# A change to a kernel

A Trainium2 kernel in raw Bass for eight cores. Each change is traced through the code before it is run; then its result is given, and at the end why.

## The inputs

From the reference program:

~~~python
kernel_name = 'mk_prb_d1_jaxref_1024_7a2002'
def setup_inputs(seed: int = 0):
    np.random.seed(seed)
    _w = jnp.asarray
    def _L0_attn_setup():
        import jax, jax.numpy as jnp
        import numpy as np
        B, T, D = (4, 2048, 1024)
        H, DK = (8, 64)
        EPS = 1e-06
        def _xavier(key, shape):
            fan_in, fan_out = (shape[1], shape[0])
            lim = float(np.sqrt(6.0 / (fan_in + fan_out)))
            return jax.random.uniform(key, shape, jnp.float32, -lim, lim)
        def _phi(u):
            return jax.nn.elu(u) + 1.0
        key = jax.random.key(seed)
        ks = jax.random.split(key, 7)
        x = jax.random.normal(ks[0], (B, T, D), jnp.float32)
        W_Q = _xavier(ks[1], (H * DK, D))
        W_K = _xavier(ks[2], (H * DK, D))
        W_V = _xavier(ks[3], (H * DK, D))
        W_g_w = _xavier(ks[4], (H * DK, D))
        W_g_b = jax.random.normal(ks[5], (H * DK,), jnp.float32) * 0.02
        W_O = _xavier(ks[6], (D, H * DK))
        decay_log = jnp.zeros((H,), jnp.float32)
        return {'x': x, 'W_Q': W_Q, 'W_K': W_K, 'W_V': W_V, 'W_g_w': W_g_w, 'W_g_b': W_g_b, 'W_O': W_O, 'decay_log': decay_log}
    _L0_attn_in = _L0_attn_setup()
    def _L0_ffn_setup():
        import jax, jax.numpy as jnp
        import numpy as np
        B, S, D, O, E, R = (8, 2048, 1024, 1024, 8, 4)
        TOP_K = 2
        SCALING = 4.0 / 4.0
        key = jax.random.key(seed)
        k0, k1, k2, k3, k4 = jax.random.split(key, 5)
        hidden_states = jax.random.normal(k0, (B, S, D), dtype=jnp.float32)
        W_lin = jax.random.normal(k1, (O, D), dtype=jnp.float32) * 0.02
        b_lin = jnp.zeros((O,), dtype=jnp.float32)
        gate_w = jax.random.normal(k2, (E, D), dtype=jnp.float32) * 0.02
        left = jax.random.normal(k3, (E, D, R), dtype=jnp.float32) * 0.02
        right = jax.random.normal(k4, (E, R, O), dtype=jnp.float32) * 0.02
        return {'hidden_states': hidden_states, 'W_lin': W_lin, 'b_lin': b_lin, 'gate_w': gate_w, 'left': left, 'right': right}
    _L0_ffn_in = _L0_ffn_setup()
    _d = {
        "L0_attn_x": _L0_attn_in["x"],
        "L0_attn_W_Q": _L0_attn_in["W_Q"],
        "L0_attn_W_K": _L0_attn_in["W_K"],
        "L0_attn_W_V": _L0_attn_in["W_V"],
        "L0_attn_W_g_w": _L0_attn_in["W_g_w"],
        "L0_attn_W_g_b": _L0_attn_in["W_g_b"],
        "L0_attn_W_O": _L0_attn_in["W_O"],
        "L0_attn_decay_log": _L0_attn_in["decay_log"],
        "L0_ffn_W_lin": _L0_ffn_in["W_lin"],
        "L0_ffn_b_lin": _L0_ffn_in["b_lin"],
        "L0_ffn_gate_w": _L0_ffn_in["gate_w"],
        "L0_ffn_left": _L0_ffn_in["left"],
        "L0_ffn_right": _L0_ffn_in["right"],
    }
    _x0 = _d["L0_attn_x"]
    _d["L0_attn_x"] = jax.random.normal(jax.random.fold_in(jax.random.key(seed), 1), (8, 2048, 1024), dtype=_x0.dtype)
    del _x0
    return _d
~~~

## The kernel

This version passes the check below.

~~~python
import numpy as np
import ml_dtypes
import concourse.bass as bass
import concourse.mybir as mybir
from concourse.bass_utils import run_bass_kernel_spmd
F32 = mybir.dt.float32
BF16 = mybir.dt.bfloat16
AF = mybir.ActivationFunctionType
ALU = mybir.AluOpType
AXX = mybir.AxisListType.X
T, D, H, DK = 2048, 1024, 8, 64
FH = H * DK
NCH = T // 128
NB = NCH // 4
KCH = D // 128
E, R = 8, 4
ER = E * R
LG = ER + E
NEG = -1.0e30
XR = 6
VR = 10
YR = 4
RR = 3
LAG = 2
XD = 12
def build_core():
    nc = bass.Bass("TRN2", target_bir_lowering=False)
    TE, VE, SE, SY, GP = nc.tensor, nc.vector, nc.scalar, nc.sync, nc.gpsimd
    def din(name, shape, dt=F32):
        return nc.dram_tensor(name, shape, dt, kind="ExternalInput").ap()
    x_d = din("x", [T, D])
    wq_d = din("wq", [128, KCH * FH])
    wk_d = din("wk", [128, KCH * FH])
    wv_d = din("wv", [128, KCH * FH])
    wg_d = din("wg", [128, KCH * FH])
    wo_d = din("wo", [128, 4 * D])
    wlin_d = din("wlin", [128, KCH * D])
    lg_d = din("lg", [128, KCH * LG])
    right_d = din("right", [ER, D])
    blin_d = din("blin", [1, D])
    ident_d = din("ident", [128, 128], BF16)
    small_d = din("small", [128, 19])
    cmat_d = din("cmat", [128, 384])
    out_d = nc.dram_tensor("out", [T, D], F32, kind="ExternalOutput").ap()
    A = nc.alloc_sbuf_tensor
    x_sb = A("x_sb", [128, XR * D], F32)
    xnfm = A("xnfm", [128, KCH * T], BF16)
    wq_sb = A("wq_sb", [128, KCH * FH], BF16)
    wk_sb = A("wk_sb", [128, KCH * FH], BF16)
    wv_sb = A("wv_sb", [128, KCH * FH], BF16)
    wg_sb = A("wg_sb", [128, KCH * FH], BF16)
    wo_sb = A("wo_sb", [128, 4 * D], BF16)
    wlin_sb = A("wlin_sb", [128, KCH * D], BF16)
    lg_sb = A("lg_sb", [128, KCH * LG], BF16)
    right_sb = A("right_sb", [128, 512], BF16)
    lo_s = A("lo_s", [128, 512], BF16)
    qfm = A("qfm", [128, 2 * 2048], BF16)
    kfm = A("kfm", [128, 2 * 2048], BF16)
    vtm = A("vtm", [128, VR * 520], BF16)
    th_g = A("th_g", [128, 2 * 2048], F32)
    ro_sb = A("ro_sb", [128, RR * D], F32)
    xn_tm = A("xn_tm", [128, 2 * D], BF16)
    A_sb = A("A_sb", [128, 1024], BF16)
    masks = A("masks", [128, 1024], BF16)
    dpq = A("dpq", [128, 512], BF16)
    dpk = A("dpk", [128, 512], BF16)
    qt_sb = A("qt_sb", [128, 2 * 512], BF16)
    ktr_sb = A("ktr_sb", [128, 2 * 2048], BF16)
    ktm_sb = A("ktm_sb", [128, 512], BF16)
    e_sb = A("e_sb", [128, 2 * 512], BF16)
    tg_sb = A("tg_sb", [128, 4 * LG], F32)
    ygtm = A("ygtm", [128, 512], BF16)
    ygfm = A("ygfm", [128, YR * 512], BF16)
    S_sb = A("S_sb", [128, 260], F32)
    SG_sb = A("SG_sb", [128, 260], F32)
    gC = A("gC", [128, 260], F32)
    S_blk = A("S_blk", [128, 4 * 130], BF16)
    thtm = A("thtm", [128, 4 * 128], BF16)
    thr = A("thr", [128, 2 * 512], BF16)
    ident = A("ident_s", [128, 128], BF16)
    small = A("small_s", [128, 19], F32)
    cmat = th_g[:, 0:384]
    mtmp = th_g[:, 2048:3072]
    bl32 = th_g[:, 3072:4096]
    nlg = A("nlg", [128, 12], F32)
    gc4 = A("gc4", [128, 4], F32)
    dk8a = A("dk8a", [128, 8], F32)
    dk8 = A("dk8", [128, 8], F32)
    gb_h = A("gb_h", [128, 4], F32)
    one_c = A("one_c", [128, 1], F32)
    dum = A("dum", [128, 1], F32)
    mhalf = A("mhalf", [128, 1], F32)
    bn6 = A("bn6", [128, 12], F32)
    mv = A("mv", [128, 2 * NCH], F32)
    ve = A("ve", [128, NCH], F32)
    nm = A("nm", [128, 8], F32)
    eps_c = A("eps_c", [128, 1], F32)
    rstd = A("rstd", [128, NCH], F32)
    nmr = A("nmr", [128, NCH], F32)
    den8 = A("den8", [128, 8], F32)
    rd8 = A("rd8", [128, 8], F32)
    lmx = A("lmx", [128, 4], F32)
    lz = A("lz", [128, 32], F32)
    e8 = A("e8", [128, 32], F32)
    es = A("es", [128, 4], F32)
    m8 = A("m8", [128, 32], F32)
    wsel = A("wsel", [128, 32], F32)
    wgt = A("wgt", [128, 32], F32)
    rs4 = A("rs4", [128, 4], F32)
    P = nc.alloc_psum_tensor
    PJ = [P("PJ0", [128, 512], F32), P("PJ1", [128, 512], F32)]
    L = [P("L0", [128, 512], F32), P("L1", [128, 512], F32)]
    SYb = [P("SY0", [128, 512], F32), P("SY1", [128, 512], F32)]
    T0 = P("T0", [128, 1024], BF16)
    T1 = P("T1", [128, 1024], BF16)
    T0f = T0[:, :].bitcast(F32)
    T1f = T1[:, :].bitcast(F32)
    TT = [T0, T1]
    KT = [L[0][:, 0:256].bitcast(BF16), L[1][:, 0:256].bitcast(BF16),
          T1[:, 0:512], T1[:, 0:512]]
    ring4 = [PJ[0], PJ[1], L[0], L[1]]
    sem = nc.alloc_semaphore
    d_x = [sem(f"d_x{c}") for c in range(NCH)]
    d_o = [sem(f"d_o{c}") for c in range(NCH)]
    d_xt = [sem(f"d_xt{c}") for c in range(NCH)]
    d_kt = [sem(f"d_kt{b}") for b in range(NB)]
    d_r = [sem(f"d_r{c}") for c in range(NCH)]
    d_id, d_sm, d_cm, d_bl = sem("d_id"), sem("d_sm"), sem("d_cm"), sem("d_bl")
    d_lg = sem("d_lg")
    d_wv, d_wq, d_wk, d_wg = ([sem(f"d_wv{i}") for i in range(4)], [sem("d_wqa"), sem("d_wqb")],
                              [sem("d_wka"), sem("d_wkb")], [sem("d_wga"), sem("d_wgb")])
    d_wl, d_wo, d_rt = sem("d_wl"), sem("d_wo"), sem("d_rt")
    pe_xtr, pe_v, pe_q, pe_k, pe_g = (sem("pe_xtr"), sem("pe_v"), sem("pe_q"), sem("pe_k"),
                                      sem("pe_g"))
    pe_tg, pe_tht, pe_ktr, pe_sc = sem("pe_tg"), sem("pe_tht"), sem("pe_ktr"), sem("pe_sc")
    pe_av, pe_st, pe_ytr, pe_o = sem("pe_av"), sem("pe_st"), sem("pe_ytr"), sem("pe_o")
    dv_ini, dv_st, dv_bn, dv_xev = sem("dv_ini"), sem("dv_st"), sem("dv_bn"), sem("dv_xev")
    dv_dec, dv_mk, dv_tgc = sem("dv_dec"), sem("dv_mk"), sem("dv_tgc")
    dv_one, dv_nm, ac_ln, dv_rt = sem("dv_one"), sem("dv_nm"), sem("ac_ln"), sem("dv_rt")
    d_lo = sem("d_lo")
    dv_m, dv_q, dv_k, dv_qt, dv_ktm = (sem("dv_m"), sem("dv_q"), sem("dv_k"), sem("dv_qt"),
                                       sem("dv_ktm"))
    dv_mask, dv_den, dv_rd, dv_norm = sem("dv_mask"), sem("dv_den"), sem("dv_rd"), sem("dv_norm")
    dv_S, dv_gate, dv_out = sem("dv_S"), sem("dv_gate"), sem("dv_out")
    dv_lmx, dv_lz, dv_t2, dv_th = sem("dv_lmx"), sem("dv_lz"), sem("dv_t2"), sem("dv_th")
    ac_dec, ac_xn, ac_xev, ac_v, ac_e, ac_g = (sem("ac_dec"), sem("ac_xn"), sem("ac_xev"),
                                               sem("ac_v"), sem("ac_e"), sem("ac_g"))
    ac_mk, ac_e8, ac_thr = sem("ac_mk"), sem("ac_e8"), sem("ac_thr")
    po_ini, po_rs, po_ve, po_sblk, po_dk = (sem("po_ini"), sem("po_rs"), sem("po_ve"),
                                            sem("po_sblk"), sem("po_dk"))
    def xc(c):
        return x_sb[:, (c % XR) * D : (c % XR) * D + D]
    def xnk(k, c, n=1):
        o = k * T + c * 128
        return xnfm[:, o : o + 128 * n]
    def xdst(c):
        return xnfm[:, :].rearrange("p (k w) -> p k w", k=KCH)[:, :, c * 128 : c * 128 + 128]
    def fm(t, b):
        return t[:, (b % 2) * 2048 : (b % 2) * 2048 + 2048]
    def fmc(t, c):
        return fm(t, c // 4).rearrange("p (m w) -> p m w", m=4)[
            :, :, 128 * (c % 4) : 128 * (c % 4) + 128]
    def ro(c):
        return ro_sb[:, (c % RR) * D : (c % RR) * D + D]
    def kts(b):
        return ktr_sb[:, (b % 2) * 2048 : (b % 2) * 2048 + 2048]
    def yg(c):
        return ygfm[:, (c % YR) * 512 : (c % YR) * 512 + 512]
    def lb(lo, n):
        return PJ[n] if lo >= 11 and lo % 2 == 1 else L[n]
    def vt(c):
        return vtm[:, (c % VR) * 520 : (c % VR) * 520 + 520]
    def sp_program():
        def load_x(c):
            if c >= XR:
                SY.wait_ge(ac_xn, c - XR + 1)
            SY.dma_start(xc(c), x_d[128 * c : 128 * c + 128, :]).then_inc(d_x[c], 16)
        def xt(c):
            SY.wait_ge(ac_xn, c + 1)
            SY.dma_start_transpose(xdst(c), xn_tm[:, (c % 2) * D : (c % 2) * D + D]
                                   ).then_inc(d_xt[c], 16)
        def kt(b, m):
            SY.wait_ge(dv_k, 4 * b + m + 1)
            if b >= 3:
                SY.wait_ge(dv_ktm, 4 * b - 4)
            SY.dma_start_transpose(
                kts(b).rearrange("p (s f) -> p s f", s=4)[:, :, 128 * m : 128 * m + 128],
                fm(kfm, b)[:, 512 * m : 512 * m + 512]).then_inc(d_kt[b], 16)
        def store(c):
            SY.wait_ge(dv_out, 2 * c + 2)
            SY.dma_start(out_d[128 * c : 128 * c + 128, :], ro(c)).then_inc(d_o[c], 16)
        def load_res(c):
            SY.dma_start(ro(c), x_d[128 * c : 128 * c + 128, :]).then_inc(d_r[c], 16)
        load_x(0)
        load_x(1)
        SY.dma_start(ident[:, :], ident_d[:, :]).then_inc(d_id, 16)
        load_x(2)
        load_x(3)
        SY.dma_start(small[:, :], small_d[:, :]).then_inc(d_sm, 16)
        SY.dma_start(cmat, cmat_d[:, :]).then_inc(d_cm, 16)
        SY.dma_start(bl32[32:33, 0:512], blin_d[:, 0:512]).then_inc(d_bl, 16)
        SY.dma_start(bl32[96:97, 0:512], blin_d[:, 512:1024]).then_inc(d_bl, 16)
        SY.wait_ge(d_wg[1], 16)
        load_x(10)
        load_x(11)
        SY.wait_ge(dv_rt, 2)
        SY.dma_start(right_sb[33:34, :], lo_s[32:33, :]).then_inc(d_lo, 16)
        SY.dma_start(right_sb[97:98, :], lo_s[96:97, :]).then_inc(d_lo, 16)
        SY.wait_ge(d_wl, 16)
        for c in range(NCH):
            b, s = c // 4, c % 4
            lo = c - LAG
            if c + 12 < NCH:
                load_x(c + 12)
            if c >= RR:
                SY.wait_ge(d_o[c - RR], 16)
            load_res(c)
            if XD <= c + 10 < NCH:
                xt(c + 10)
            if c < NCH - 4:
                kt(b + 1, s)
            if lo >= 0:
                store(lo)
        store(NCH - 2)
        c = NCH - 1
        for n in range(2):
            SY.wait_ge(dv_out, 2 * c + n + 1)
            SY.dma_start(out_d[128 * c : 128 * c + 128, 512 * n : 512 * n + 512],
                         ro(c)[:, 512 * n : 512 * n + 512]).then_inc(d_o[c], 16)
        for c in range(NCH - 1):
            SY.wait_ge(d_o[c], 16)
        SY.wait_ge(d_o[NCH - 1], 32)
    def wload(dst, srcd, s):
        GP.dma_start(dst[:, :], srcd[:, :]).then_inc(s, 16)
    def wload_half(dst, srcd, hf, s):
        o = 4 * FH * hf
        GP.dma_start(dst[:, o : o + 4 * FH], srcd[:, o : o + 4 * FH]).then_inc(s[hf], 16)
    def xload(c):
        if c >= XR:
            GP.wait_ge(ac_xn, c - XR + 1)
        GP.dma_start(xc(c), x_d[128 * c : 128 * c + 128, :]).then_inc(d_x[c], 16)
    def rs(c):
        GP.wait_ge(dv_st, c + 1)
        GP.tensor_scalar(ve[:, c : c + 1], mv[:, 2 * c + 1 : 2 * c + 2], 1e-5, None,
                         ALU.add).then_inc(po_ve, 1)
        GP.wait_ge(po_ve, 2 * (c - 8) + 1)
        GP.tensor_tensor(rstd[:, c : c + 1], ve[:, c : c + 1], mhalf[:, :],
                         ALU.pow).then_inc(po_ve, 1)
        GP.wait_ge(po_ve, 2 * (c - 8) + 2)
        GP.tensor_scalar(nmr[:, c : c + 1], mv[:, 2 * c : 2 * c + 1], rstd[:, c : c + 1], -1.0,
                         ALU.mult, ALU.mult).then_inc(po_rs, 1)
    def pool_program():
        GP.memset(mhalf[:, :], -0.5).then_inc(po_ini, 1)
        GP.wait_ge(d_x[0], 16)
        for i in range(4):
            o = 2 * FH * i
            GP.dma_start(wv_sb[:, o : o + 2 * FH], wv_d[:, o : o + 2 * FH]).then_inc(d_wv[i], 16)
        wload_half(wq_sb, wq_d, 0, d_wq)
        xload(4)
        xload(5)
        wload_half(wq_sb, wq_d, 1, d_wq)
        xload(6)
        xload(7)
        wload_half(wk_sb, wk_d, 0, d_wk)
        wload_half(wk_sb, wk_d, 1, d_wk)
        wload(lg_sb, lg_d, d_lg)
        wload_half(wg_sb, wg_d, 0, d_wg)
        wload_half(wg_sb, wg_d, 1, d_wg)
        GP.wait_ge(dv_ini, 1)
        for n in range(2):
            GP.dma_start(right_sb[64 * n : 64 * n + ER, :],
                         right_d[:, 512 * n : 512 * n + 512]).then_inc(d_rt, 16)
            GP.dma_start(right_sb[64 * n + 32 : 64 * n + 33, :],
                         blin_d[:, 512 * n : 512 * n + 512]).then_inc(d_rt, 16)
        xload(8)
        xload(9)
        GP.wait_ge(po_ini, 1)
        GP.wait_ge(ac_dec, 3)
        GP.tensor_copy(gC[:, :].rearrange("p (q w) -> p q w", q=4),
                       gc4[:, :].unsqueeze(2).to_broadcast([128, 4, 65]))
        GP.tensor_copy(dpk[:, :].rearrange("p (h w) -> p h w", h=8),
                       dk8[:, :].unsqueeze(2).to_broadcast([128, 8, 64])).then_inc(po_dk, 1)
        wload(wlin_sb, wlin_d, d_wl)
        wload(wo_sb, wo_d, d_wo)
        rs(8)
        rs(9)
        for c in range(NCH):
            if c + 10 < NCH:
                rs(c + 10)
            if c < NCH - 1:
                GP.wait_ge(dv_S, c + 1)
                for e in range(2):
                    GP.tensor_scalar(
                        S_blk[:, :].rearrange("p (q w) -> p q w", q=4)[:, :, 65 * e : 65 * e + 65],
                        S_sb[:, :].rearrange("p (q w) -> p q w", q=4),
                        small[:, 17 + e : 18 + e], None, ALU.mult)
                GP.wait_ge(po_dk, 1)
                GP.tensor_tensor(SG_sb[:, :], S_sb[:, :], gC[:, :],
                                 ALU.mult).then_inc(po_sblk, 1)
    def xtr(c):
        t = TT[c % 2] if c < 8 else T0
        TE.wait_ge(ac_xn, c + 1)
        for k in range(KCH):
            ins = TE.transpose(t[:, 128 * k : 128 * k + 128],
                               xn_tm[:, (c % 2) * D + 128 * k : (c % 2) * D + 128 * k + 128],
                               ident[:, :])
        ins.then_inc(pe_xtr, 1)
    def tgp(b):
        for ci in range(4):
            for k in range(KCH):
                ins = TE.matmul(T0f[:, LG * ci : LG * ci + LG], xnk(k, 4 * b + ci),
                                lg_sb[:, LG * k : LG * k + LG],
                                start=(k == 0), stop=(k == KCH - 1))
        ins.then_inc(pe_tg, 1)
    def tht(b):
        TE.wait_ge(dv_th, b + 1)
        for ci in range(4):
            ins = TE.transpose(T0[:, 128 * ci : 128 * ci + 128],
                               thtm[:, 128 * ci : 128 * ci + 128], ident[:, :])
        ins.then_inc(pe_tht, 1)
    def vproj(c, bank, k0=0, k1=KCH):
        for k in range(k0, k1):
            ins = TE.matmul(bank[:, :], xnk(k, c), wv_sb[:, FH * k : FH * k + FH],
                            start=(k == 0), stop=(k == KCH - 1))
        if k1 == KCH:
            ins.then_inc(pe_v, 1)
    def fproj(w, b, m, bank, s, k0=0, k1=KCH):
        for k in range(k0, k1):
            ins = TE.matmul(bank[:, :], w[:, FH * k + 128 * m : FH * k + 128 * m + 128],
                            xnk(k, 4 * b, 4), start=(k == 0), stop=(k == KCH - 1))
        if k1 == KCH:
            ins.then_inc(s, 1)
    def ktr(c):
        for p in range(4):
            ins = TE.transpose(KT[c][:, 128 * p : 128 * p + 128], fmc(kfm, c)[:, p, :],
                               ident[:, :])
        ins.then_inc(pe_ktr, 1)
    def scores(c):
        for p in range(4):
            for e in range(2):
                ins = TE.matmul(SYb[e][:, 128 * p : 128 * p + 128],
                                fmc(kfm, c)[64 * e : 64 * e + 64, p, :],
                                fmc(qfm, c)[64 * e : 64 * e + 64, p, :],
                                start=True, stop=True)
        ins.then_inc(pe_sc, 1)
    def lin(c, n):
        for k in range(KCH):
            TE.matmul(lb(c, n)[:, :], xnk(k, c),
                      wlin_sb[:, D * k + 512 * n : D * k + 512 * n + 512],
                      start=False, stop=False)
    def rightmm(c):
        o = ((c // 4) % 2) * 512 + 128 * (c % 4)
        for n in range(2):
            TE.matmul(lb(c, n)[:, :], thr[64 * n : 64 * n + 64, o : o + 128],
                      right_sb[64 * n : 64 * n + 64, :], start=True, stop=False)
    def av(c):
        qo = (c % 2) * 512
        for p in range(4):
            bank = SYb[p // 2]
            o = 130 * (p % 2)
            for e in range(2):
                TE.matmul(bank[:, o + 65 * e : o + 65 * e + 65],
                          A_sb[:, 512 * e + 128 * p : 512 * e + 128 * p + 128],
                          vt(c)[:, 65 * (2 * p + e) : 65 * (2 * p + e) + 65],
                          start=(p % 2 == 0 and e == 0), stop=False)
            ins = TE.matmul(bank[:, o : o + 130],
                            qt_sb[:, qo + 128 * p : qo + 128 * p + 128],
                            S_blk[:, 130 * p : 130 * p + 130],
                            start=False, stop=(p % 2 == 1))
        ins.then_inc(pe_av, 1)
    def state(c):
        for p in range(4):
            for e in range(2):
                h = 2 * p + e
                ins = TE.matmul(T1f[64 * e : 64 * e + 64, 65 * p : 65 * p + 65],
                                ktm_sb[:, 64 * h : 64 * h + 64],
                                vt(c)[:, 65 * h : 65 * h + 65],
                                start=True, stop=True, tile_position=(0, 64 * e))
        ins.then_inc(pe_st, 1)
    def ytr(c):
        for p in range(4):
            ins = TE.transpose(T1[:, 128 * p : 128 * p + 128],
                               ygtm[:, 128 * p : 128 * p + 128], ident[:, :])
        ins.then_inc(pe_ytr, 1)
    def oproj(c, n):
        for j in range(4):
            ins = TE.matmul(lb(c, n)[:, :],
                            yg(c)[:, 128 * j : 128 * j + 128],
                            wo_sb[:, D * j + 512 * n : D * j + 512 * n + 512],
                            start=False, stop=(j == 3))
        ins.then_inc(pe_o, 1)
    def kproj(c):
        TE.wait_ge(ac_g, c + 4)
        fproj(wk_sb, c // 4 + 1, c % 4, PJ[1], pe_k)
    def gproj(c):
        TE.wait_ge(dv_k, c + 5)
        fproj(wg_sb, c // 4 + 1, c % 4, PJ[1], pe_g)
    def vslot(c):
        if c + 8 < XD:
            TE.wait_ge(ac_xev, c + 1)
        else:
            TE.wait_ge(d_xt[c + 8], 16)
        TE.wait_ge(dv_q, c + 5)
        vproj(c + 8, PJ[0])
    def right_pair(lo):
        if lo == 0:
            TE.wait_ge(ac_v, 8)
            TE.wait_ge(d_rt, 64)
            TE.wait_ge(d_lo, 32)
        elif lo <= 10:
            TE.wait_ge(dv_out, 2 * lo)
        elif lo == 11:
            TE.wait_ge(dv_q, NCH)
            TE.wait_ge(ac_g, NCH)
        else:
            TE.wait_ge(dv_out, 2 * lo - 2)
        TE.wait_ge(ac_thr, lo // 4 + 1)
        rightmm(lo)
    def lin_group(lo, n):
        if lo == 0:
            TE.wait_ge(d_wl, 16)
        lin(lo, n)
    def o_group(lo, n):
        if lo == 0:
            TE.wait_ge(d_wo, 16)
        TE.wait_ge(dv_gate, lo + 1)
        oproj(lo, n)
    def pe_program():
        TE.wait_ge(d_id, 16)
        xtr(0)
        xtr(1)
        TE.wait_ge(dv_xev, 1)
        xtr(2)
        TE.wait_ge(dv_xev, 2)
        TE.wait_ge(d_wv[0], 16)
        for c in range(4):
            if c == 3:
                xtr(3)
            TE.wait_ge(dv_xev, c + 1)
            vproj(c, ring4[c], 0, 2)
        for i in range(1, 4):
            TE.wait_ge(d_wv[i], 16)
            for c in range(4):
                vproj(c, ring4[c], 2 * i, 2 * i + 2)
        TE.wait_ge(d_wq[0], 16)
        for m in range(4):
            TE.wait_ge(ac_v, m + 1)
            fproj(wq_sb, 0, m, ring4[m], pe_q, 0, 4)
        TE.wait_ge(dv_xev, 3)
        xtr(4)
        TE.wait_ge(d_wq[1], 16)
        for m in range(4):
            fproj(wq_sb, 0, m, ring4[m], pe_q, 4, 8)
        TE.wait_ge(dv_xev, 4)
        xtr(5)
        for c in (4, 5):
            TE.wait_ge(dv_xev, c + 1)
            TE.wait_ge(dv_q, c - 3)
            vproj(c, ring4[c - 4])
        TE.wait_ge(d_wk[0], 16)
        for m in range(4):
            if m < 2:
                TE.wait_ge(dv_q, m + 3)
            else:
                TE.wait_ge(ac_v, m + 3)
            fproj(wk_sb, 0, m, ring4[(m + 2) % 4], pe_k, 0, 4)
        TE.wait_ge(d_wk[1], 16)
        for m in range(4):
            fproj(wk_sb, 0, m, ring4[(m + 2) % 4], pe_k, 4, 8)
        xtr(6)
        TE.wait_ge(dv_xev, 6)
        xtr(7)
        TE.wait_ge(d_wg[0], 16)
        for m in range(4):
            TE.wait_ge(dv_k, m + 1)
            fproj(wg_sb, 0, m, ring4[(m + 2) % 4], pe_g, 0, 4)
        TE.wait_ge(d_wg[1], 16)
        for m in range(4):
            fproj(wg_sb, 0, m, ring4[(m + 2) % 4], pe_g, 4, 8)
        TE.wait_ge(dv_xev, 7)
        TE.wait_ge(d_lg, 16)
        tgp(0)
        for c in (6, 7):
            TE.wait_ge(dv_xev, c + 1)
            TE.wait_ge(ac_g, c - 5)
            vproj(c, L[c - 6])
        for c in range(NCH):
            b, s = c // 4, c % 4
            lo = c - LAG
            more = c < NCH - 4
            TE.wait_ge(dv_k, 4 * b + 4)
            if c < LAG:
                TE.wait_ge(ac_v, 7 + c)
            elif c < 4:
                TE.wait_ge(dv_gate, c)
            if c < 4:
                ktr(c)
            if c > 0:
                TE.wait_ge(dv_norm, c)
            scores(c)
            if lo >= 0:
                right_pair(lo)
            if more:
                if s == 0 and b > 0:
                    for ci in range(4 * b + 4, 4 * b + 8):
                        if ci < XD:
                            TE.wait_ge(ac_xev, ci - 7)
                        else:
                            TE.wait_ge(d_xt[ci], 16)
                if c == 0:
                    TE.wait_ge(ac_g, 3)
                elif c <= 8:
                    TE.wait_ge(ac_v, c + 8)
                else:
                    TE.wait_ge(dv_q, c + 4)
                fproj(wq_sb, b + 1, s, PJ[0], pe_q)
            if c + 8 < XD:
                if c > 0:
                    TE.wait_ge(ac_xev, c)
                if s == 3:
                    TE.wait_ge(dv_tgc, b + 2)
                if c == 0:
                    TE.wait_ge(dv_tgc, 1)
                if s == 1:
                    TE.wait_ge(ac_thr, b + 1)
                xtr(c + 8)
            if lo >= 0:
                lin_group(lo, 0)
            elif more:
                kproj(c)
            TE.wait_ge(dv_mask, c + 1)
            TE.wait_ge(dv_qt, c + 1)
            TE.wait_ge(ac_v, c + 1)
            if c > 0:
                TE.wait_ge(po_sblk, c)
            av(c)
            if c < NCH - 1:
                TE.wait_ge(dv_ktm, c + 1)
                if c == 0:
                    TE.wait_ge(dv_xev, 8)
                elif c < LAG or c >= 4:
                    TE.wait_ge(dv_gate, c)
                state(c)
            if lo >= 0:
                if more:
                    kproj(c)
                o_group(lo, 0)
                lin_group(lo, 1)
            else:
                vslot(c)
                gproj(c)
            TE.wait_ge(dv_norm, c + 1)
            if c < NCH - 1:
                TE.wait_ge(dv_S, c + 1)
            ytr(c)
            if lo >= 0 and c + 8 < NCH:
                vslot(c)
            if s == 2 and more:
                if c + 8 < XD:
                    TE.wait_ge(ac_xev, c + 1)
                else:
                    TE.wait_ge(ac_thr, b + 1)
                tgp(b + 1)
            if s == 0:
                if c + 8 < XD:
                    TE.wait_ge(ac_xev, c + 1)
                tht(b)
            if lo >= 0:
                o_group(lo, 1)
            if lo >= 0 and more:
                gproj(c)
        for lo in range(NCH - LAG, NCH):
            right_pair(lo)
            for n in range(2):
                lin_group(lo, n)
                o_group(lo, n)
    def stats(c):
        VE.wait_ge(d_x[c], 16)
        VE.bn_stats(bn6[:, 0:6], xc(c)[:, 0:512])
        VE.bn_stats(bn6[:, 6:12], xc(c)[:, 512:1024]).then_inc(dv_bn, 1)
        VE.wait_ge(dv_bn, c + 1)
        VE.bn_aggr(mv[:, 2 * c : 2 * c + 2], bn6[:, :]).then_inc(dv_st, 1)
        VE.wait_ge(dv_st, c + 1)
        if c < 8:
            VE.tensor_scalar(nm[:, c : c + 1], mv[:, 2 * c : 2 * c + 1], -1.0, None,
                             ALU.mult).then_inc(dv_nm, 1)
    def xev_v(c):
        VE.wait_ge(pe_xtr, c + 1)
        VE.tensor_copy(xdst(c), TT[c % 2][:, :].rearrange("p (k w) -> p k w", k=KCH)
                       ).then_inc(dv_xev, 1)
    def phi(n, bank, dst, s):
        i = n % 2
        VE.wait_ge(ac_e, n + 1)
        VE.tensor_scalar(e_sb[:, 512 * i : 512 * i + 512], e_sb[:, 512 * i : 512 * i + 512],
                         1.0, None, ALU.min).then_inc(dv_m, 1)
        VE.wait_ge(dv_m, n + 1)
        VE.scalar_tensor_tensor(dst, bank[:, :], 0.0, e_sb[:, 512 * i : 512 * i + 512],
                                ALU.max, ALU.add).then_inc(s, 1)
    def qt(c):
        VE.wait_ge(dv_q, 4 * (c // 4) + 4)
        if c >= 2:
            VE.wait_ge(pe_av, c - 1)
        VE.tensor_tensor(qt_sb[:, (c % 2) * 512 : (c % 2) * 512 + 512].rearrange(
            "p (m w) -> p m w", m=4), fmc(qfm, c),
            dpq[:, :].rearrange("p (m w) -> p m w", m=4), ALU.mult).then_inc(dv_qt, 1)
    def top2a(b):
        lg3 = tg_sb[:, :].rearrange("p (c w) -> p c w", c=4)[:, :, ER:LG]
        VE.wait_ge(pe_tg, b + 1)
        VE.tensor_copy(tg_sb[:, :], T0f[:, 0 : 4 * LG]).then_inc(dv_tgc, 1)
        VE.wait_ge(dv_tgc, b + 1)
        VE.reduce_max(lmx[:, :], lg3, AXX).then_inc(dv_lmx, 1)
        VE.wait_ge(dv_lmx, b + 1)
        VE.tensor_tensor(lz[:, :].rearrange("p (c w) -> p c w", c=4), lg3,
                         lmx[:, :].unsqueeze(2).to_broadcast([128, 4, E]),
                         ALU.subtract).then_inc(dv_lz, 1)
    def top2b(b):
        e3 = e8[:, :].rearrange("p (c w) -> p c w", c=4)
        w3 = wsel[:, :].rearrange("p (c w) -> p c w", c=4)
        g3 = wgt[:, :].rearrange("p (c w) -> p c w", c=4)
        m3 = m8[:, :].rearrange("p (c w) -> p c w", c=4)
        VE.wait_ge(ac_e8, b + 1)
        VE.reduce_sum(es[:, :], e3, AXX)
        for ci in range(4):
            ins = VE.max(m8[:, 8 * ci : 8 * ci + 8], e8[:, 8 * ci : 8 * ci + 8])
        ins.then_inc(dv_t2, 1)
        VE.wait_ge(dv_t2, 5 * b + 1)
        VE.reciprocal(rs4[:, :], es[:, :])
        VE.tensor_tensor(w3, e3, m3[:, :, 1:2].to_broadcast([128, 4, E]),
                         ALU.is_ge).then_inc(dv_t2, 1)
        VE.wait_ge(dv_t2, 5 * b + 2)
        VE.tensor_tensor(w3, w3, e3, ALU.mult).then_inc(dv_t2, 1)
        VE.wait_ge(dv_t2, 5 * b + 3)
        VE.tensor_tensor(g3, w3, rs4[:, :].unsqueeze(2).to_broadcast([128, 4, E]),
                         ALU.mult).then_inc(dv_t2, 1)
        VE.wait_ge(dv_t2, 5 * b + 4)
        if b > 0:
            VE.wait_ge(pe_tht, b)
        t3 = thtm[:, :].rearrange("p (c w) -> p c w", c=4)
        for r in range(R):
            ins = VE.tensor_tensor(
                t3[:, :, E * r : E * r + E],
                tg_sb[:, :].rearrange("p (c w) -> p c w", c=4)[:, :, E * r : E * r + E],
                g3, ALU.mult)
        ins.then_inc(dv_t2, 1)
        VE.wait_ge(dv_t2, 5 * b + 5)
        VE.tensor_copy(t3[:, :, 64 : 64 + ER], t3[:, :, 0:ER]).then_inc(dv_th, 1)
    def outv(lo, n):
        VE.wait_ge(d_r[lo], 16)
        VE.wait_ge(pe_o, 2 * lo + n + 1)
        VE.tensor_tensor(ro(lo)[:, 512 * n : 512 * n + 512], lb(lo, n)[:, :],
                         ro(lo)[:, 512 * n : 512 * n + 512], ALU.add).then_inc(dv_out, 1)
    def dve_program():
        VE.memset(eps_c[:, :], 1e-5)
        VE.memset(one_c[:, :], 1.0).then_inc(dv_one, 1)
        VE.memset(right_sb[:, :], 0.0).then_inc(dv_ini, 1)
        VE.memset(thtm[:, :], 0.0).then_inc(dv_ini, 1)
        VE.memset(S_blk[:, :], 0.0)
        VE.memset(SG_sb[:, :], 0.0)
        VE.wait_ge(dv_ini, 2)
        VE.memset(thtm[:, :].rearrange("p (c w) -> p c w", c=4)[:, :, 32:34], 1.0)
        VE.memset(thtm[:, :].rearrange("p (c w) -> p c w", c=4)[:, :, 96:98], 1.0)
        VE.memset(vtm[:, :].rearrange("p (c w) -> p c w", w=65)[:, :, 64:65],
                  1.0).then_inc(dv_ini, 1)
        stats(0)
        stats(1)
        stats(2)
        xev_v(0)
        stats(3)
        xev_v(1)
        xev_v(2)
        xev_v(3)
        VE.wait_ge(d_sm, 16)
        VE.tensor_scalar(gb_h[:, :], small[:, 0:4], 0.5, None, ALU.mult).then_inc(dv_ini, 1)
        VE.wait_ge(ac_dec, 1)
        VE.tensor_scalar(nlg[:, :], nlg[:, :], 1e15, None, ALU.min).then_inc(dv_dec, 1)
        VE.wait_ge(ac_dec, 2)
        VE.tensor_scalar(dk8a[:, :], nlg[:, 0:8], small[:, 16:17], None,
                         ALU.mult).then_inc(dv_dec, 1)
        VE.wait_ge(d_cm, 16)
        for h in range(H):
            o = (h % 2) * 512 + (h // 2) * 128
            ins = VE.scalar_tensor_tensor(mtmp[:, o : o + 128], cmat[:, 0:128],
                                          nlg[:, h : h + 1], cmat[:, 128:256],
                                          ALU.mult, ALU.add)
        ins.then_inc(dv_mk, 1)
        stats(4)
        stats(5)
        xev_v(4)
        for m in range(2):
            phi(m, ring4[m], fm(qfm, 0)[:, 512 * m : 512 * m + 512], dv_q)
        xev_v(5)
        for m in range(2, 4):
            phi(m, ring4[m], fm(qfm, 0)[:, 512 * m : 512 * m + 512], dv_q)
        stats(6)
        stats(7)
        VE.wait_ge(ac_mk, 1)
        qt(0)
        for m in range(4):
            phi(4 + m, ring4[(m + 2) % 4], fm(kfm, 0)[:, 512 * m : 512 * m + 512], dv_k)
        xev_v(6)
        xev_v(7)
        stats(8)
        top2a(0)
        stats(9)
        VE.wait_ge(d_bl, 32)
        VE.wait_ge(d_rt, 64)
        for p in (32, 96):
            VE.tensor_tensor(lo_s[p : p + 1, :], bl32[p : p + 1, 0:512], right_sb[p : p + 1, :],
                             ALU.subtract).then_inc(dv_rt, 1)
        top2b(0)
        VE.wait_ge(po_dk, 1)
        for c in range(NCH):
            b, s = c // 4, c % 4
            lo = c - LAG
            more = c < NCH - 4
            if c < 4:
                VE.wait_ge(pe_ktr, c + 1)
                ktile = KT[c]
            else:
                VE.wait_ge(d_kt[b], 64)
                ktile = kts(b)[:, 512 * s : 512 * s + 512]
            if c > 0:
                VE.wait_ge(pe_st, c)
            VE.tensor_tensor(ktm_sb[:, :], ktile, dpk[:, :], ALU.mult).then_inc(dv_ktm, 1)
            VE.wait_ge(pe_sc, c + 1)
            VE.tensor_tensor(A_sb[:, 0:512], SYb[0][:, :], masks[:, 0:512], ALU.mult)
            VE.tensor_tensor(A_sb[:, 512:1024], SYb[1][:, :], masks[:, 512:1024],
                             ALU.mult).then_inc(dv_mask, 1)
            if s == 3 and more:
                top2b(b + 1)
            if more:
                phi(8 + 2 * c, PJ[0], fm(qfm, b + 1)[:, 512 * s : 512 * s + 512], dv_q)
            if c + 10 < NCH and lo >= 0:
                stats(c + 10)
            if more and lo < 0:
                phi(9 + 2 * c, PJ[1], fm(kfm, b + 1)[:, 512 * s : 512 * s + 512], dv_k)
            VE.wait_ge(pe_av, c + 1)
            VE.tensor_scalar(den8[:, 0:4],
                             SYb[0][:, 0:260].rearrange("p (h w) -> p h w", h=4)[:, :, 64:65],
                             1e-6, 2.0, ALU.add, ALU.mult)
            VE.tensor_scalar(den8[:, 4:8],
                             SYb[1][:, 0:260].rearrange("p (h w) -> p h w", h=4)[:, :, 64:65],
                             1e-6, 2.0, ALU.add, ALU.mult).then_inc(dv_den, 1)
            VE.wait_ge(dv_den, c + 1)
            VE.reciprocal(rd8[:, :], den8[:, :]).then_inc(dv_rd, 1)
            VE.wait_ge(dv_rd, c + 1)
            if c > 0:
                VE.wait_ge(pe_ytr, c)
            for q in range(2):
                ins = VE.tensor_tensor(
                    ygtm[:, 256 * q : 256 * q + 256].rearrange("p (h w) -> p h w", h=4),
                    SYb[q][:, 0:260].rearrange("p (h w) -> p h w", h=4)[:, :, 0:64],
                    rd8[:, 4 * q : 4 * q + 4].unsqueeze(2).to_broadcast([128, 4, 64]),
                    ALU.mult)
            ins.then_inc(dv_norm, 1)
            if c < NCH - 1:
                VE.wait_ge(pe_st, c + 1)
                if c > 0:
                    VE.wait_ge(po_sblk, c)
                VE.tensor_tensor(S_sb[:, :], T1f[:, 0:260], SG_sb[:, :],
                                 ALU.add).then_inc(dv_S, 1)
            if more and lo >= 0:
                phi(9 + 2 * c, PJ[1], fm(kfm, b + 1)[:, 512 * s : 512 * s + 512], dv_k)
            if c + 10 < NCH and lo < 0:
                stats(c + 10)
            if lo >= 0:
                outv(lo, 0)
            if c < NCH - 1:
                qt(c + 1)
            VE.wait_ge(pe_ytr, c + 1)
            VE.wait_ge(ac_g, 4 * b + 4)
            if c >= YR:
                VE.wait_ge(pe_o, 2 * (c - YR) + 2)
            VE.scalar_tensor_tensor(
                yg(c).rearrange("p (m w) -> p m w", m=4), fmc(th_g, c), 1.0,
                T1[:, 0:512].rearrange("p (m w) -> p m w", m=4),
                ALU.add, ALU.mult).then_inc(dv_gate, 1)
            if s == 2 and more:
                top2a(b + 1)
            if lo >= 0:
                outv(lo, 1)
        for lo in range(NCH - LAG, NCH):
            outv(lo, 0)
            outv(lo, 1)
    def xn(c):
        if c < 8:
            SE.wait_ge(dv_st, c + 1)
            SE.activation(ve[:, c : c + 1], mv[:, 2 * c + 1 : 2 * c + 2], AF.Ln,
                          bias=eps_c[:, :]).then_inc(ac_ln, 1)
            SE.wait_ge(ac_ln, 3 * c + 1)
            SE.activation(rstd[:, c : c + 1], ve[:, c : c + 1], AF.Exp,
                          scale=-0.5).then_inc(ac_ln, 1)
            SE.wait_ge(ac_ln, 3 * c + 2)
            SE.wait_ge(dv_nm, c + 1)
            SE.activation(nmr[:, c : c + 1], nm[:, c : c + 1], AF.Identity,
                          scale=rstd[:, c : c + 1]).then_inc(ac_ln, 1)
            SE.wait_ge(ac_ln, 3 * c + 3)
        else:
            SE.wait_ge(po_rs, c - 7)
        SE.wait_ge(d_x[c], 16)
        if c >= XD + 2:
            SE.wait_ge(d_xt[c - 2], 16)
        elif c >= 2:
            SE.wait_ge(pe_xtr, c - 1)
        SE.activation(xn_tm[:, (c % 2) * D : (c % 2) * D + D], xc(c), AF.Identity,
                      bias=nmr[:, c : c + 1], scale=rstd[:, c : c + 1]).then_inc(ac_xn, 1)
    def xev_s(c):
        t = TT[c % 2] if c < 8 else T0
        SE.wait_ge(pe_xtr, c + 1)
        SE.copy(xdst(c), t[:, :].rearrange("p (k w) -> p k w", k=KCH)).then_inc(ac_xev, 1)
    def vev(c, bank):
        SE.wait_ge(pe_v, c + 1)
        if c >= VR:
            SE.wait_ge(pe_av, c - VR + 1)
        SE.copy(vt(c).rearrange("p (h w) -> p h w", h=8)[:, :, 0:64],
                bank[:, :].rearrange("p (h w) -> p h w", h=8)).then_inc(ac_v, 1)
    def eexp(n, bank):
        if n in (2, 3, 4, 5):
            SE.wait_ge(dv_q, n - 1)
        elif n in (6, 7, 8, 9):
            SE.wait_ge(dv_k, n - 5)
        elif n >= 10 and n % 2 == 0:
            SE.wait_ge(dv_q, n // 2)
        elif n >= 10:
            SE.wait_ge(dv_k, (n - 1) // 2)
        SE.activation(e_sb[:, 512 * (n % 2) : 512 * (n % 2) + 512], bank[:, :],
                      AF.Exp).then_inc(ac_e, 1)
    def tanhg(b, m, bank):
        SE.wait_ge(pe_g, 4 * b + m + 1)
        if b >= 2:
            SE.wait_ge(dv_gate, 4 * (b - 2) + 4)
        SE.activation(fm(th_g, b)[:, 512 * m : 512 * m + 512], bank[:, :], AF.Tanh,
                      bias=gb_h[:, m : m + 1], scale=0.5).then_inc(ac_g, 1)
    def e8exp(b):
        SE.wait_ge(dv_lz, b + 1)
        if b > 0:
            SE.wait_ge(dv_th, b)
        SE.activation(e8[:, :], lz[:, :], AF.Exp).then_inc(ac_e8, 1)
    def threv(b):
        SE.wait_ge(pe_tht, b + 1)
        if b >= 2:
            SE.wait_ge(pe_o, 8 * (b - 2) + 8)
        SE.copy(thr[:, (b % 2) * 512 : (b % 2) * 512 + 512],
                T0[:, 0:512]).then_inc(ac_thr, 1)
    def act_program():
        SE.wait_ge(dv_one, 1)
        SE.activation(dum[:, :], one_c[:, :], AF.Exp)
        for c in range(4):
            xn(c)
        SE.wait_ge(dv_ini, 4)
        SE.activation(nlg[:, :], small[:, 4:16], AF.Exp, scale=-1.0).then_inc(ac_dec, 1)
        SE.wait_ge(dv_dec, 1)
        SE.activation(nlg[:, :], nlg[:, :], AF.Ln, bias=one_c[:, :]).then_inc(ac_dec, 1)
        SE.wait_ge(dv_dec, 2)
        SE.activation(dk8[:, :], dk8a[:, :], AF.Exp)
        SE.activation(gc4[:, :], nlg[:, 8:12], AF.Exp, scale=-128.0)
        SE.wait_ge(d_cm, 16)
        for p in range(4):
            ins = SE.activation(dpq[:, 128 * p : 128 * p + 128], cmat[:, 256:384], AF.Exp,
                                scale=nlg[:, 8 + p : 9 + p])
        ins.then_inc(ac_dec, 1)
        SE.wait_ge(dv_mk, 1)
        SE.activation(masks[:, :], mtmp, AF.Exp).then_inc(ac_mk, 1)
        for c in range(4):
            vev(c, ring4[c])
        xn(4)
        xn(5)
        for m in range(4):
            SE.wait_ge(pe_q, m + 1)
            eexp(m, ring4[m])
        vev(4, ring4[0])
        vev(5, ring4[1])
        xn(6)
        xn(7)
        for m in range(4):
            SE.wait_ge(pe_k, m + 1)
            eexp(4 + m, ring4[(m + 2) % 4])
        for m in range(4):
            tanhg(0, m, ring4[(m + 2) % 4])
        xn(8)
        e8exp(0)
        vev(6, L[0])
        vev(7, L[1])
        xn(9)
        SE.wait_ge(dv_rt, 2)
        for c in range(NCH):
            b, s = c // 4, c % 4
            lo = c - LAG
            more = c < NCH - 4
            if more:
                SE.wait_ge(pe_q, c + 5)
                eexp(8 + 2 * c, PJ[0])
            if c + 8 < XD:
                xev_s(c + 8)
            if more and lo < 0:
                SE.wait_ge(pe_k, c + 5)
                eexp(9 + 2 * c, PJ[1])
                vev(c + 8, PJ[0])
            if c + 10 < NCH:
                xn(c + 10)
            if more and lo >= 0:
                SE.wait_ge(pe_k, c + 5)
                eexp(9 + 2 * c, PJ[1])
            if c + 8 < NCH and lo >= 0:
                vev(c + 8, PJ[0])
            if s == 2 and more:
                e8exp(b + 1)
            if s == 0:
                threv(b)
            if more:
                tanhg(b + 1, s, PJ[1])
    sp_program()
    pool_program()
    pe_program()
    dve_program()
    act_program()
    return nc
_NC_CACHE = []
def _get_nc():
    if not _NC_CACHE:
        _NC_CACHE.append(build_core())
    return _NC_CACHE[0]
def make_inmaps(inputs):
    f32 = np.float32
    asc = np.ascontiguousarray
    x = np.asarray(inputs["L0_attn_x"], f32)
    def wT(w, kk):
        return np.asarray(w, f32).T.reshape(kk, 128, -1)
    def pm(w):
        return asc(w.transpose(1, 0, 2)).reshape(128, -1)
    wq = pm(wT(inputs["L0_attn_W_Q"], KCH))
    wk = pm(wT(inputs["L0_attn_W_K"], KCH))
    wv = pm(wT(inputs["L0_attn_W_V"], KCH))
    wg = pm(wT(inputs["L0_attn_W_g_w"], KCH))
    wo = pm(wT(inputs["L0_attn_W_O"], 4))
    wlin = pm(wT(inputs["L0_ffn_W_lin"], KCH))
    gatew = wT(inputs["L0_ffn_gate_w"], KCH)
    left = np.transpose(np.asarray(inputs["L0_ffn_left"], f32), (1, 2, 0)
                        ).reshape(KCH, 128, ER)
    lg = pm(np.concatenate([left, gatew], axis=2))
    right = asc(np.transpose(np.asarray(inputs["L0_ffn_right"], f32), (1, 0, 2)
                             ).reshape(ER, D))
    blin = np.asarray(inputs["L0_ffn_b_lin"], f32).reshape(1, D)
    wgb = np.asarray(inputs["L0_attn_W_g_b"], f32).reshape(4, 128).T
    decay = np.asarray(inputs["L0_attn_decay_log"], f32).reshape(1, H)
    dec_rep = np.broadcast_to(decay, (128, H))
    dec_pair = np.concatenate([np.broadcast_to(decay[:, 0::2], (64, 4)),
                               np.broadcast_to(decay[:, 1::2], (64, 4))], axis=0)
    sig = np.arange(128, dtype=f32)[:, None]
    tau = np.arange(128, dtype=f32)[None, :]
    valid = (sig <= tau)
    expt = (-(tau - sig) * valid).astype(f32)
    maskadd = np.where(valid, 0.0, NEG).astype(f32)
    eqm = np.broadcast_to(-(tau + 1.0), (128, 128)).astype(f32)
    e127 = (-(127.0 - sig)).astype(f32)
    lo = (sig < 64).astype(f32)
    hi = (sig >= 64).astype(f32)
    ident = np.eye(128, dtype=ml_dtypes.bfloat16)
    cmat = asc(np.concatenate([expt, maskadd, eqm], axis=1))
    small = asc(np.concatenate([wgb, dec_rep, dec_pair, e127, lo, hi], axis=1).astype(f32))
    base = {"wq": wq, "wk": wk, "wv": wv, "wg": wg, "wo": wo, "wlin": wlin,
            "lg": lg, "right": right, "blin": blin,
            "ident": ident, "cmat": cmat, "small": small}
    in_maps = []
    for core in range(8):
        m = dict(base)
        m["x"] = asc(x[core])
        in_maps.append(m)
    return in_maps
def kernel(L0_attn_x, L0_attn_W_Q, L0_attn_W_K, L0_attn_W_V, L0_attn_W_g_w,
           L0_attn_W_g_b, L0_attn_W_O, L0_attn_decay_log, L0_ffn_W_lin,
           L0_ffn_b_lin, L0_ffn_gate_w, L0_ffn_left, L0_ffn_right):
    inputs = dict(
        L0_attn_x=L0_attn_x, L0_attn_W_Q=L0_attn_W_Q, L0_attn_W_K=L0_attn_W_K,
        L0_attn_W_V=L0_attn_W_V, L0_attn_W_g_w=L0_attn_W_g_w,
        L0_attn_W_g_b=L0_attn_W_g_b, L0_attn_W_O=L0_attn_W_O,
        L0_attn_decay_log=L0_attn_decay_log, L0_ffn_W_lin=L0_ffn_W_lin,
        L0_ffn_b_lin=L0_ffn_b_lin, L0_ffn_gate_w=L0_ffn_gate_w,
        L0_ffn_left=L0_ffn_left, L0_ffn_right=L0_ffn_right)
    nc = _get_nc()
    in_maps = make_inmaps(inputs)
    res = run_bass_kernel_spmd(nc, in_maps, core_ids=list(range(8)))
    return np.stack([np.asarray(r["out"], np.float32) for r in res.results], axis=0)
~~~

## The check

Each version is built for the chip and then run in the instruction-level simulator with its race detector on. The run must end, and the outputs must be finite and agree with the reference within bounds. A version can fail by a data race, a semaphore race, a deadlock, NaN or inf, wrong values, a read of memory that it has not written, or a refusal by the build. The simulator fills memory that was never written with NaN and refuses most reads of bytes that still belong to an earlier tile.

## Change 1, to the kernel above

~~~diff
--- before.py
+++ after.py
@@ -117,7 +117,8 @@
     T1f = T1[:, :].bitcast(F32)
     TT = [T0, T1]
     KT = [L[0][:, 0:256].bitcast(BF16), L[1][:, 0:256].bitcast(BF16),
-          T1[:, 0:512], T1[:, 0:512]]
+          L[0][:, 0:256].bitcast(BF16), T1[:, 0:512]]
+    TH0 = L[1][:, 256:512].bitcast(BF16)
     ring4 = [PJ[0], PJ[1], L[0], L[1]]
     sem = nc.alloc_semaphore
     d_x = [sem(f"d_x{c}") for c in range(NCH)]
@@ -315,7 +316,7 @@
     def tht(b):
         TE.wait_ge(dv_th, b + 1)
         for ci in range(4):
-            ins = TE.transpose(T0[:, 128 * ci : 128 * ci + 128],
+            ins = TE.transpose((TH0 if b == 0 else T0)[:, 128 * ci : 128 * ci + 128],
                                thtm[:, 128 * ci : 128 * ci + 128], ident[:, :])
         ins.then_inc(pe_tht, 1)
     def vproj(c, bank, k0=0, k1=KCH):
@@ -407,6 +408,7 @@
             TE.wait_ge(ac_v, 8)
             TE.wait_ge(d_rt, 64)
             TE.wait_ge(d_lo, 32)
+            TE.wait_ge(dv_ktm, 3)
         elif lo <= 10:
             TE.wait_ge(dv_out, 2 * lo)
         elif lo == 11:
@@ -489,16 +491,20 @@
             lo = c - LAG
             more = c < NCH - 4
             TE.wait_ge(dv_k, 4 * b + 4)
-            if c < LAG:
-                TE.wait_ge(ac_v, 7 + c)
-            elif c < 4:
+            if c == 0:
+                TE.wait_ge(ac_v, 7)
+            elif c == 1:
+                TE.wait_ge(ac_v, 8)
+            elif c == 2:
+                TE.wait_ge(dv_ktm, 1)
+            elif c == 3:
                 TE.wait_ge(dv_gate, c)
             if c < 4:
                 ktr(c)
             if c > 0:
                 TE.wait_ge(dv_norm, c)
             scores(c)
-            if lo >= 0:
+            if lo > 0:
                 right_pair(lo)
             if more:
                 if s == 0 and b > 0:
@@ -521,9 +527,11 @@
                     TE.wait_ge(dv_tgc, b + 2)
                 if c == 0:
                     TE.wait_ge(dv_tgc, 1)
-                if s == 1:
+                if s == 1 and b > 0:
                     TE.wait_ge(ac_thr, b + 1)
                 xtr(c + 8)
+            if lo == 0:
+                right_pair(0)
             if lo >= 0:
                 lin_group(lo, 0)
             elif more:
@@ -538,7 +546,7 @@
                 TE.wait_ge(dv_ktm, c + 1)
                 if c == 0:
                     TE.wait_ge(dv_xev, 8)
-                elif c < LAG or c >= 4:
+                elif c != 3:
                     TE.wait_ge(dv_gate, c)
                 state(c)
             if lo >= 0:
@@ -562,8 +570,8 @@
                     TE.wait_ge(ac_thr, b + 1)
                 tgp(b + 1)
             if s == 0:
-                if c + 8 < XD:
-                    TE.wait_ge(ac_xev, c + 1)
+                if b == 0:
+                    TE.wait_ge(ac_v, 8)
                 tht(b)
             if lo >= 0:
                 o_group(lo, 1)
@@ -841,7 +849,7 @@
         if b >= 2:
             SE.wait_ge(pe_o, 8 * (b - 2) + 8)
         SE.copy(thr[:, (b % 2) * 512 : (b % 2) * 512 + 512],
-                T0[:, 0:512]).then_inc(ac_thr, 1)
+                (TH0 if b == 0 else T0)[:, 0:512]).then_inc(ac_thr, 1)
     def act_program():
         SE.wait_ge(dv_one, 1)
         SE.activation(dum[:, :], one_c[:, :], AF.Exp)
~~~

### Trace

1. The diff, hunk by hunk.
- `KT[2]` moves from `T1[:, 0:512]` to `L[0][:, 0:256]` as bf16. The new `TH0` is `L[1]` fp32 columns 256 to 511, 512 bf16, in the same bank as `KT[1]` (columns 0 to 255).
- `tht(0)` writes `TH0` instead of `T0`.
- `right_pair(0)` gains `wait_ge(dv_ktm, 3)`.
- Before `ktr(2)` the wait `dv_gate >= 2` becomes `dv_ktm >= 1`; `right_pair(0)` leaves its place after `scores(2)`.
- Before `xtr(9)` (c=1) the `ac_thr >= 1` wait is dropped; `right_pair(0)` now follows `xtr(10)`.
- `state(2)` gains `dv_gate >= 2`.
- Before `tht(b)`, `ac_xev >= c + 1` goes; `ac_v >= 8` comes for b=0.
- `threv(0)` reads `TH0`.

2. Legality. `L[1][:, 256:512].bitcast(BF16)` starts at byte 1024 of the bank and spans 1024 bytes. Each transpose writes 128 bf16 with unit step at a 4-byte boundary. The Trainium skill, "PSUM — Partial Sum Buffer", says such a transpose lands each element at its own address. No new memory is allocated.

3. Bank L[0]. From `vproj(6)` to `rightmm(0)` its users in order are `vproj(6)`, `vev(6)`, `ktr(0)`, the VectorE read `tensor_tensor(ktm_sb, ktile, dpk)` at c=0, `ktr(2)`, the same read at c=2, then `rightmm(0)`.
Can `ktr(2)` overwrite `KT[0]` while it is read? That read increments `dv_ktm` to 1, and `ktr(2)` waits `dv_ktm >= 1`. The read at c=2 waits `pe_ktr >= 3`. `rightmm(0)` waits `dv_ktm >= 3`, the increment of that read. VectorE reaches it needing `pe_ktr >= 3` and `pe_st >= 2`, both issued on TensorE earlier, so the wait is met.

4. Bank T1 at c=2. The old `dv_gate >= 2` protected `ktr(2)` writing T1 against the gate read of c=1. Now the first T1 writer at c=2 is `state(2)`, which takes `dv_gate >= 2` through `elif c != 3`. At c=3 the wait `dv_gate >= 3` before `ktr(3)` still covers `state(3)`. T1 stays ordered.

5. Moving `right_pair(0)`. It still precedes `lin_group(0, 0)`, so its `start=True` matmuls open both groups before the `start=False` ones. At c=2 TensorE passes `ac_v >= 10` and `ac_xev >= 2` first, which come from ScalarE trip c=1 and need only earlier TensorE work. `ac_thr >= 1` in `right_pair(0)` orders `threv(0)`'s read of `TH0` before `rightmm(0)` overwrites L[1]. `dv_ktm >= 3` implies that the `KT[1]` read is done.

6. T0 for b=0, with the waits removed. `tht(0)` no longer touches T0, so neither `ac_xev >= 1` before it nor `ac_thr >= 1` before `xtr(9)` is needed for T0. `xtr(9)` keeps `TE.wait_ge(ac_xev, c)`, value 1, which closes `xev_s(8)`'s read.

7. T0 for b=1, 2, 3, where `tht(b)` now has no wait but `dv_th >= b + 1`. With XD=12 the old condition `c + 8 < XD` held only at c=0 among c = 0, 4, 8, 12, so nothing is lost at c=4, 8, 12. For `tht(1)`: `xev_s(11)` is covered by `ac_xev >= 4` at c=4 (`ci - 7` with ci=11), and `top2a(1)`'s T0 read by `dv_th >= 2`. Likewise `s == 1 and b > 0` inside `c + 8 < XD` never holds, and at c=5 and c=9 it did not run before either.

8. T0 at `tgp(1)`, c=2. It waits `ac_xev >= 3`, after `xev_s(10)`; `threv(0)` is no longer a T0 reader. Closed.

9. Bank L[1] up to `tht(0)`. `vev(7, L[1])` raises `ac_v` to 8 (four, then 5, 6, 7, 8), and `tht(0)` waits for 8. `tanhg(0, 1, ring4[3])` read L[1] earlier, and `vproj(7)` waited `ac_g >= 2`. The write of `TH0` is ordered, and `threv(0)` waits `pe_tht >= 1` before its first read.

10. Bank L[1] after `tht(0)`. Two things follow: ScalarE's `threv(0)` reads columns 256 to 511, and TensorE's `ktr(1)` writes `KT[1]`, columns 0 to 255, on all 128 partitions of the same bank. Is anything between them?
TensorE after `tht(0)` at the end of c=0: `lo` is -2, so nothing else is issued. At c=1 it passes `dv_k >= 4`, already met at c=0, and `ac_v >= 8`, already met before `tht(0)`. Then `ktr(1)` runs at once.
ScalarE at c=0: `eexp(8)`, `xev_s(8)`, `eexp(9)`, `vev(8)`, `xn(10)`, `threv(0)`, `tanhg(1, 0)`. `threv(0)` waits only `pe_tht >= 1`. No wait on `pe_ktr` exists on ScalarE. `xn(10)` waits `po_rs >= 3`, `d_x[10]` and `pe_xtr >= 9`, none of which follows `ktr(1)`: `stats(10)` sits in VectorE trip c=0.
So `ktr(1)` does not wait for `ac_thr`, and `threv(0)` does not wait for `pe_ktr >= 2`. The pair is unordered.

11. The VectorE read of `KT[1]` at c=1 against the same `threv(0)`. It waits `pe_ktr >= 2` and `pe_st >= 1`. Is ScalarE's progress implied? The last VectorE wait on ScalarE in trip c=0 is `ac_e >= 10` in `phi(9)`, plus `ac_g >= 4`, met before the loop. Both precede `threv(0)` in ScalarE's program. VectorE first learns of `threv(0)` through `ac_e >= 11` in `phi(10)`, after the `KT[1]` read. This pair is unordered too.

12. Do disjoint columns save it? The Trainium skill, "PSUM — Partial Sum Buffer", states that any two of TensorE, ScalarE and VectorE on one bank and quadrant collide, at different addresses too and read against read, and that guards belong to the bank and quadrant. Here both accesses cover all four quadrants of L[1]. In the earlier version `threv(0)` read T0, and the next T0 writer waited `ac_thr >= 1`; that guard was dropped and none was placed before `ktr(1)`. Both `ktr(1)` and `threv(0)` are released by the end of `tht(0)`, so overlap in time is likely.

13. Data and hangs. The transposes of `ktr(1)` clear bits, not data, and write only columns 0 to 255, so `TH0` keeps its values absent a collision. The new waits (`dv_ktm` 1 and 3, `dv_gate` 2, `ac_v` 8) each have producers that depend only on earlier TensorE instructions; `dv_gate >= 2` needs `ytr(1)` and `qt(2)`, which needs `pe_av >= 1`. No cycle appears.

14. Weighing. The build, the counts and the byte-level orderings hold. The single fault is bank L[1] at the turn from c=0 to c=1: `threv(0)` reading `TH0` is unordered against the `ktr(1)` write and against the VectorE read of `KT[1]`. The missing order exists on every schedule, and the write by `ktr(1)` is met first. A pass would require that only byte overlap counts. The forecast is a PSUM bank conflict reported as a data race.

Verdict before the run: it fails with a data race (chance of passing: 22 in 100).

### Result

The version failed with a data race.

~~~text
PsumBankConflict: PSUM bank conflict (core 0): Activation READ(L1) and the earlier PE WRITE(L1) both use PSUM bank 3, partitions 0-31, and nothing orders them: the earlier instruction is PE instruction #340 and engine Activation is only synchronized with PE instructions through #336.
Prior Instruction I-750 :  PE Matmult out=[dt.bfloat16@L1_set+384:[[1024, 128], [1, 128]]] in=[dt.bfloat16@ident_s_set:[[128, 128], [1, 128]], dt.bfloat16@kfm_set+1664:[[4096, 128], [1, 128]]] start_tensor_calc=True stop_tensor_calc=True is_transpose=True tile_size=(128, 128) tile_position=(0, 0)  update:S[pe_ktr]++1
Current Instruction I-3430 : ACT TensorCopy out=[dt.bfloat16@thr_set:[[1024, 128], [1, 512]]] in=[dt.bfloat16@L1_set+512:[[1024, 128], [1, 512]]]  update:S[ac_thr]++1
~~~

## Trying a fix

Steps 10 to 12 found this fault. I-750, PE #340, is the last transpose of `ktr(1)`, at offset 384 of `L1`; I-3430 is `threv(0)` reading `TH0` at offset 512. Activation's #336 is likely the end of `tht(0)`. Moving `KT[1]` leaves the bank to `TH0`, without a new wait.

~~~diff
--- before.py
+++ after.py
@@ -117,5 +117,5 @@
     T1f = T1[:, :].bitcast(F32)
     TT = [T0, T1]
-    KT = [L[0][:, 0:256].bitcast(BF16), L[1][:, 0:256].bitcast(BF16),
+    KT = [L[0][:, 0:256].bitcast(BF16), L[0][:, 0:256].bitcast(BF16),
           L[0][:, 0:256].bitcast(BF16), T1[:, 0:512]]
     TH0 = L[1][:, 256:512].bitcast(BF16)
~~~

`TH0` is now alone in L[1] from `vev(7)` until `rightmm(0)`, which waits `ac_thr >= 1`. The new risk is three `ktr` tiles on the same bytes of L[0]. `state(0)` and `state(1)` already wait `dv_ktm` 1 and 2 on TensorE, so `ktr(1)` and `ktr(2)` follow the earlier reads; `right_pair(0)` waits 3. No count, space or wait changes. A second hidden fault in T0 or T1 remains possible, but recounting those banks shows none. Chance of passing: 91 in 100.

The patched version passed the check.

The pass bears out the bank conflict, and the patch cures it: `ktr(1)` and the VectorE read of its tile now use L[0], away from `threv(0)`. The pair of step 11 was not tested alone, and the patched version was not run on a chip. No wait is added, and the change is kept whole; only a separate bank for `KT[1]` is given up. A wait `ac_thr >= 1` before `ktr(1)` would also order both pairs (not run).

## Why change 1 failed

The bytes are disjoint. The deciding rule is in the Trainium skill, "PSUM — Partial Sum Buffer": two engines must be kept apart per bank and quadrant, not per address. In the original kernel `threv(0)` read `T0`, guarded by `ac_thr >= 1` before `xtr(9)`, and `ktr(1)` needed only `ac_v >= 8` against `vev(7, L[1])`. A chip would be harmed wherever the two overlap: that page reports `PSUM_COLLISION` and wrong reads (not run).

The trace in hindsight. Steps 10 and 12 decided it: one found the missing order, the other supplied the bank rule. The message settles the doubt left in step 14, since it reports a conflict over a bank although the two accesses share no bytes. The pair of step 11 follows from the code but is not named in the message; the patched version removes it together with the first pair, so no run tested it alone. One remark of step 12 goes too far: the end of `tht(0)` alone does not release `threv(0)`, which also stands behind `xn(10)`, and `xn(10)` needs `stats(10)` through `po_rs >= 3`. How likely the two are to overlap in time was therefore not shown; the fault is the missing order.

To carry over. When a PSUM buffer is moved into free columns of a bank that already holds another buffer, list every access to that bank by TensorE, ScalarE and VectorE and find an order, through one semaphore or a chain of waits and program order, between each cross-engine pair on the same quadrant; disjoint columns order nothing.
